# A change to a kernel

A Trainium2 kernel in raw Bass. Each change is traced through the code before it is run; then its result is given, and at the end why.

## The inputs

From the reference program:

~~~python
kernel_name = 'mk_seq_postln_d1_jaxref_r4_a4c088'
~~~

The reference program's inputs, by name, type and shape:

~~~text
L0_attn_hidden_states: float32 [2, 2048, 256]
L0_attn_w_qkv: float32 [1024, 256]
L0_attn_w_gated: float32 [512, 256]
L0_attn_w_proj: float32 [256, 512]
L0_attn_decay: float32 [8]
L0_ffn_w_gate: float32 [704, 256]
L0_ffn_w_up: float32 [704, 256]
L0_ffn_w_down: float32 [256, 704]
~~~

## The kernel

This version passes the check below. Parts that the changes do not touch are left out, as marked.

~~~python
from contextlib import ExitStack
import numpy as np
import concourse.bass as bass
from concourse import mybir
from concourse.alu_op_type import AluOpType as ALU
F32 = mybir.dt.float32
BF16 = mybir.dt.bfloat16
F32R = mybir.dt.float32r
U32 = mybir.dt.uint32
I32 = mybir.dt.int32
ACT = mybir.ActivationFunctionType
AX = mybir.AxisListType
P = 128
BATCH, SEQ, DM = 2, 2048, 256
QK, VD, HEADS = 256, 512, 8
DQ, DV = QK // HEADS, VD // HEADS
FF = 704
BLOCK = 16
KC = DM // P
# ... lines 20 to 22 left out
GROUPS = 2
PER = HEADS // GROUPS
WIN = 2 * QK + 2 * VD
BANK = 512
GU = 2 * FF
GU_TILES = GU // P
VC = VD // P
# ... lines 30 to 38 left out
SIZE_BY, SIZE_FROM = 2.0 ** 22, 1.5 * 2.0 ** 22
H_STEPS = 4
ROOT_A = (8.0 / 3.0) ** 0.2
ROOT_GUESS = 0x5F1FFFF9
ROOT_K = 0.703952253 / ROOT_A
ROOT_C = 0.703952253 * 2.38924456 / ROOT_A
ROOT_1 = -(10.0 / 3.0) / ROOT_A ** 2
ROOT_2 = 5.0 / ROOT_A ** 4
POW_STEPS = 2 + P.bit_length() - 1
POW_PITCH = 264
LOOP_FROM, LOOP_TO = 3, TILES // 2 - 1
PIECES = LOOP_TO - LOOP_FROM
W4 = GU_TILES * DM + KC * FF
PIECE = W4 // PIECES
assert PIECE * PIECES == W4 and PIECE % BLOCK == 0
NORMS = HEADS + 1
ZEROED = 4
LAG = 3
NORM_STEPS = 8
PAIR_STEPS = 10
def slot(h):
    return 2 * (h % PER) + h // PER
def retention_ffn(nc, x_tok, x_feat, w_in, w_proj, w_gu, w_down, decay, tables, eye, pow_dram, out):
    with ExitStack() as ctx:
        def sb(name, shape, dt=F32):
            return ctx.enter_context(nc.sbuf_tensor(name, shape, dt))
        def psum(name, shape):
            return ctx.enter_context(nc.psum_tensor(name, shape, F32))
        def sem(name):
            return ctx.enter_context(nc.semaphore(name))
        turn = psum("turn", [P, BANK])
        wide_banks = psum("wide_banks", [P, 5, BANK])
        proj, score = wide_banks[:, 0:3], wide_banks[:, 3:5]
        row_scores = wide_banks[:, 1:5, 0:GROUPS * P]
        mixed = psum("mixed", [P, BANK])
        upd_y = psum("upd_y", [P, GROUPS * DV + DM])
        upd = upd_y[:, 0:GROUPS * DV].rearrange("p (g v) -> p g v", v=DV)
        y = upd_y[:, GROUPS * DV:]
        ident = sb("ident", [P, P])
        win_hi = sb("win_hi", [P, KC, WIN], F32R)
        win_lo = sb("win_lo", [P, KC, WIN], F32R)
        w4 = sb("w4", [P, W4])
        wgu_hi = sb("wgu_hi", [P, KC, GU], F32R)
        wgu_lo = sb("wgu_lo", [P, KC, GU], F32R)
        powers = sb("powers", [HEADS, POW_PITCH])
        dcol = sb("dcol", [HEADS, 1])
        dq = sb("dq", [P, GROUPS, P])
        shared = sb("shared", [P, 7 * HEADS * P])
        def views(buffer, *shapes):
            parts, at = [], 0
            for shape in shapes:
                size = int(np.prod(shape))
                axes = "abc"[:len(shape)]
                dims = dict(zip(axes, shape))
                flat = buffer[:, at:at + size]
                parts.append(flat if len(shape) == 1 else flat.rearrange(f"p ({' '.join(axes)}) -> p {' '.join(axes)}", **dims))
                at += size
            return parts
        rot, vs, gate, gated, state_bd, ret, dmask = views(
            shared, (2, 2 * QK), (2, VD), (2, VD), (2, VD), (2, GROUPS, PER * DV), (HEADS, P), (HEADS, P))
        xf = sb("xf", [P, 2, KC, P])
        x_hi = sb("x_hi", [P, 2, KC, P], F32R)
# ... lines 101 to 104 left out
        qkT = sb("qkT", [P, 2 * GROUPS, P])
        qdT = sb("qdT", [P, GROUPS, P])
        kd = sb("kd", [P, QK])
        state = sb("state", [P, 2, GROUPS, DV])
        v_mean = sb("v_mean", [P, KC * HEADS])
        stats = sb("stats", [P, 6])
        moments = sb("moments", [P, 2, 1 + NORMS])
        var, root, rsq, fine, poly, rstd = (sb(k, [P, 2, NORMS]) for k in ("var", "root", "rsq", "fine", "poly", "rstd"))
        shift = sb("shift", [P, 2, 1])
        squares = sb("squares", [P, VD])
# ... lines 115 to 121 left out
        def quantiser(name, cols, bufs, **given):
            return {"amax": sb(name + "_amax", [P, cols // BLOCK]), "inv": sb(name + "_inv", [P, cols // BLOCK]),
                    "scale": sb(name + "_scale", [P, bufs, cols // BLOCK]),
                    **{k: given[k] if k in given else sb(name + "_" + k, [P, bufs, cols]) for k in ("unit", "rounder")},
                    "step": sem(name + "_step"), "rounder_ready": sem(name + "_rounder_ready"),
                    "rounded": sem(name + "_rounded"), "ready": sem(name + "_ready")}
# ... lines 128 to 131 left out
        to_state = 2 * (2 * QK + 3 * VD)
        silu, h, hq, resid2, y_out, _, h_unit, h_packed = views(
            shared, (FF,), (FF,), (2, FF), (2, DM), (2, DM), (to_state - 4 * FF - 4 * DM,), (2, FF), (2, FF))
        h_steps, h_size = (h_packed[:, k].bitcast(BF16).rearrange("p (b k) -> p b k", k=FF) for k in range(2))
        (hT_hi, wdown_hi), (hT_lo, wdown_lo) = (
            views(w[:].rearrange("p c n -> p (c n)"), (2, FC * P), (FC, DM)) for w in (win_hi, win_lo))
        h_fp4 = quantiser("h", FF, 2, unit=h_unit, rounder=h_size)
        h_shifted = sem("h_shifted")
        xq = sb("xq", [P, 2, DM])
        xq_hi = sb("xq_hi", [P, 2, KC, P], F32R)
        xq_lo = sb("xq_lo", [P, 2, KC, P], F32R)
        stats2 = sb("stats2", [P, 2, 6])
        moments2 = sb("moments2", [P, 2, 2])
# ... lines 145 to 157 stand in the diff
        v_copied, gate_ready = sem("v_copied"), sem("gate_ready")
        v_mean_ready, v_centred = sem("v_mean_ready"), sem("v_centred")
        cos_done, sin_done, rot_ready = sem("cos_done"), sem("sin_done"), sem("rot_ready")
        turned, qkT_ready, rowtile_done = sem("turned"), sem("qkT_ready"), sem("rowtile_done")
        scores_done, ret_ready = sem("scores_done"), sem("ret_ready")
        qd_ready, kd_ready = sem("qd_ready"), sem("kd_ready")
        out_done, upd_done = sem("out_done"), sem("upd_done")
        state_summed, state_placed = sem("state_summed"), sem("state_placed")
        squared, opened_ready, heads_summed, resid_stats_done, resid_summed = (
            sem(s) for s in ("squared", "opened_ready", "heads_summed", "resid_stats_done", "resid_summed"))
        joint_step = sem("joint_step")
        rstd_ready, joint_ready, gated_ready = sem("rstd_ready"), sem("joint_ready"), sem("gated_ready")
        gated_turned, gatedT_ready, gatedT_lo_ready, y_done = (sem(s) for s in ("gated_turned", "gatedT_ready", "gatedT_lo_ready", "y_done"))
        wproj_hi_ready, wproj_lo_ready = sem("wproj_hi_ready"), sem("wproj_lo_ready")
        resid_done, x1_ready = sem("resid_done"), sem("x1_ready")
        w_turned, w_hi_ready, w_lo_ready = sem("w_turned"), sem("w_hi_ready"), sem("w_lo_ready")
        xT_done, xq_hi_ready, xq_lo_ready = sem("xT_done"), sem("xq_hi_ready"), sem("xq_lo_ready")
        gu_done = [sem(f"gu{j}_done") for j in range(3)]
        silu_done = [sem("silu0_done"), sem("silu1_done")]
        h_done = [sem("h0_done"), sem("h1_done")]
# ... lines 178 to 183 stand in the diff
        out_dram = out.rearrange("b (c p) k -> c b p k", p=P)
        w4_gu = w4[:, 0:GU_TILES * DM].rearrange("p (r k) -> p r k", k=DM)
        w4_down = w4[:, GU_TILES * DM:W4].rearrange("p (r k) -> p r k", k=FF)
        raw, wproj = views(x1[:].rearrange("p t k -> p (t k)"), (KC, WIN), (VC, DM))
        GU_COLS = [(BANK * j, min(BANK, GU - BANK * j)) for j in range(3)]
        G1 = FF - BANK
        U1 = BANK - G1
        GU_GROUPS = [(c, r, min(4, GU_TILES - r)) for c in range(KC) for r in range(0, GU_TILES, 4)]
        W_GROUPS = len(GU_GROUPS) + FC // 2
        W_PARTS = [range(0, 3), range(3, 5), range(5, W_GROUPS)]
        head_cols = lambda t: t.rearrange("p (h v) -> p h v", v=DV)
        x1_flat, steps_flat, scales_flat = (t[:].rearrange("p t k -> p (t k)") for t in (x1, x_steps, x_scales))
        over_blocks = lambda t: t.rearrange("p (b e) -> p b e", e=BLOCK)
        spread = lambda t: t.unsqueeze(2).to_broadcast([P, t.shape[1], BLOCK])
        def need(eng, s, value):
            if not (isinstance(value, int) and value <= 0):
# ... lines 200 to 220 left out
        def valid(n):
            return not isinstance(n, int) or 0 <= n < TILES
        def in_turn(n):
            return valid(n) and valid(n + LAG)
        def weights(n, part):
            return W_PARTS[part] if isinstance(n, int) and n == TILES - 1 else ()
        def resid2_of(n, b):
            return (resid if isinstance(n, int) and n // 2 == TILES // 2 - 2 else resid2)[:, b]
        def z_of(n):
            return (turn if isinstance(n, int) and n == TILES - 1 else mixed)[:, 0:DM]
# ... lines 231 to 234 left out
        def columns(t, n):
            if not isinstance(n, int):
                return t[:, bass.ds((n - 5) * (t.shape[1] // TILES), 2 * (t.shape[1] // TILES))]
# ... lines 238 to 241 left out
        def loads(n, b):
            return 16 * ((n - b) // 2 + 1) if isinstance(n, int) else 8 * (n - b) + 16
        block = ctx.enter_context(nc.Block())
        @block.sync
        def _(sp):
            def load_xf(c, b):
                n = 2 * c + b
                need(sp, x_hi_ready, n - 1)
                need(sp, x_lo_ready, n - 1)
                sp.dma_start(xf[:, b], xf_dram[c, b]).then_inc(ld_xf[b], 16)
            def load_xt(c, b):
                need(sp, resid_done, 2 * c + b - 1)
                sp.dma_start(xt[:, b], xt_dram[c, b]).then_inc(ld_xt[b], 16)
            def load_tab(c):
                need(sp, cos_done, 2 * c)
                need(sp, sin_done, 2 * c)
                sp.dma_start(tab[:], tab_dram[c]).then_inc(ld_tab, 16)
            load_xf(0, 0)
            sp.dma_start(dcol[:], decay.rearrange("(h a) -> h a", a=1)).then_inc(ld_decay, 16)
# ... lines 261 to 279 stand in the diff
            load_tab(1)
            def load_chunk(c):
                load_xf(c + 1, 0)
                load_xf(c + 1, 1)
                load_tab(c + 1)
                for b in range(2):
                    load_xt(c - 1, b)
            load_chunk(1)
            with sp.Fori(2, CHUNKS - 1) as c:
                load_chunk(c)
            for c in (CHUNKS - 2, CHUNKS - 1):
                for b in range(2):
                    load_xt(c, b)
            def store(c, b):
                sp.wait_ge(out_ready, 2 * c + b + 1)
                sp.dma_start(out_dram[c, b], y_out[:, b]).then_inc(stored[b], 16)
            with sp.Fori(0, CHUNKS) as c:
                for b in range(2):
                    store(c, b)
            for b in range(2):
                sp.wait_ge(stored[b], 16 * CHUNKS)
        @block.scalar
        def _(act):
            for j in range(WIN // BANK):
                cols = slice(BANK * j, BANK * (j + 1))
                act.dma_start(raw[:, :, cols], w_in.rearrange("(c p) n -> p c n", p=P)[:, :, cols]).then_inc(ld_win[j], 16)
            def split_x(n, b):
                act.wait_ge(ld_xf[b], loads(n, b))
                need(act, g_done, n - 1)
                act.activation(x_hi[:, b], xf[:, b], ACT.Copy).then_inc(x_hi_ready, 1)
# ... lines 310 to 313 left out
            def round_x_from(n):
                act.wait_ge(x_fp4["step"], FP4_STEPS // 2 * (n - 2))
                part = x_fp4["rounder"][:, 0, 0:width(n)]
                act.activation(part, part, ACT.Copy, bias=ROUNDER_FROM, scale=ROUNDER_BY).then_inc(x_fp4["rounder_ready"], 2)
            def round_w_from(piece):
                act.wait_ge(w_fp4["step"], FP4_STEPS * (piece + 1))
                part = w_fp4["rounder"][:, 0]
                act.activation(part, part, ACT.Copy, bias=ROUNDER_FROM, scale=ROUNDER_BY).then_inc(w_fp4["rounder_ready"], 1)
# ... lines 322 to 333 left out
            def open_gate(n, b):
                act.wait_ge(g_done, n + 1)
                need(act, opened_ready, n - 1)
                act.activation(gate[:, b], proj[:, 2], ACT.Silu).then_inc(gate_ready, 1)
            def square_heads(n):
                act.wait_ge(out_done, n + 1)
                need(act, heads_summed, n)
                act.activation(squares[:], mixed[:], ACT.Square, scale=DV ** -0.5).then_inc(squared, 1)
            def normalise_heads(n, b):
# ... lines 343 to 345 left out
                for k in range(HEADS):
                    cols = slice(DV * k, DV * (k + 1))
                    last = act.activation(gated[:, b, cols], opened[:, b, cols], ACT.Copy, scale=rstd[:, b, 1 + k:2 + k])
# ... lines 349 to 354 left out
            def place_state(n, b):
                act.wait_ge(state_summed, n + 1)
                act.wait_ge(out_done, n + 1)
                for j in range(PER):
                    rows = slice(DQ * j, DQ * (j + 1))
                    last = act.activation(state_bd[rows, b, :, DV * j:DV * (j + 1)], state[rows, b], ACT.Copy)
                last.then_inc(state_placed, 1)
            def body(n, b, piece):
# ... lines 363 to 366 left out
                if valid(n + 2) and not (isinstance(n, int) and n < 0):
                    split_x(n + 2, b)
# ... lines 369 to 378 left out
                if b == 1 and tiles_of(n - 1):
                    round_x_from(n - 1)
                if valid(n + 1):
                    copy_v(n + 1, 1 - b)
                if isinstance(n, int) and n == 0:
                    act.wait_ge(ld_proj, 16)
                    act.activation(wproj_hi[:], wproj, ACT.Copy).then_inc(wproj_hi_ready, 1)
                if valid(n):
                    square_heads(n)
                for group in weights(n, 1):
                    turn_weights(group)
                if b == 0 and tiles_of(n):
# ... lines 391 to 404 stand in the diff
                    c, r, m = GU_GROUPS[group]
                    act.activation(wgu_hi[:, c, P * r:P * (r + m)], proj[:, group % 3, 0:P * m], ACT.Copy).then_inc(w_hi_ready, 1)
                    return
                c = 2 * (group - len(GU_GROUPS))
                src = proj[:, group % 3]
                old = DM if c + 2 == FC else BANK
                act.activation(wdown_hi[:, c:c + 2].rearrange("p c n -> p (c n)")[:, 0:old], src[:, 0:old], ACT.Copy).then_inc(w_hi_ready, 1)
                if old < BANK:
                    act.activation(wdown_hi[F_OLD:P, c + 1], src[F_OLD:P, old:BANK], ACT.Copy).then_inc(w_hi_ready, 1)
            def split_xq(n, b):
                act.wait_ge(xT_done, n + 1)
                need(act, gu_done[2], n - 1)
                need(act, xq_lo_ready, n)
                act.activation(xq_hi[:, b].rearrange("p c t -> p (c t)"), turn[:, 0:DM], ACT.Copy).then_inc(xq_hi_ready, 1)
            def open_ffn(n, part):
                act.wait_ge(gu_done[part], n + 1)
                need(act, h_done[1], n)
                cols = (0, BANK) if part == 0 else (BANK, FF)
                act.activation(silu[:, cols[0]:cols[1]], proj[:, part, 0:cols[1] - cols[0]], ACT.Silu).then_inc(silu_done[part], 1)
            def split_h(n, b):
                act.wait_ge(hT_done, n + 1)
                need(act, z_done, n - 1)
                act.activation(hT_hi[:, b, 0:BANK], score[:, 0], ACT.Copy)
                act.activation(hT_hi[:, b, BANK:], score[:, 1, 0:FC * P - BANK], ACT.Copy).then_inc(hT_hi_ready, 1)
# ... lines 429 to 449 left out
                if n < 2:
                    normalise_heads(TILES - 2 + n, n)
                if n == 0:
                    norm_x1(TILES)
                elif n == 2:
                    round_x_from(TILES)
                elif n == 4:
                    norm_x1(TILES + 2)
                elif n == 6:
                    round_x_from(TILES + 2)
                    norm_x1(TILES + 4)
                    round_x_from(TILES + 4)
            both_loops(act, body, ffn_body, finish)
        @block.vector
        def _(dve):
            dve.memset(powers[:], 0.0).then_inc(zeroed, 1)
            dve.memset(state[:], 0.0).then_inc(zeroed, 1)
            dve.memset(state_bd[:], 0.0).then_inc(zeroed, 1)
            dve.memset(moments[:], 1.0).then_inc(zeroed, 1)
            dve.memset(w_fp4["scale"][:], 0.0).then_inc(w_fp4["ready"], 1)
            dve.wait_ge(zeroed, ZEROED)
            dve.memset(powers[:, P:P + 1], 1.0).then_inc(pow_step, 1)
            dve.wait_ge(ld_decay, 16)
            dve.tensor_copy(powers[:, P + 1:P + 2], dcol[:]).then_inc(pow_step, 1)
            m, steps = 1, 2
            while m < P:
                dve.wait_ge(pow_step, steps)
                dve.tensor_scalar(powers[:, P + 1 + m:P + 1 + 2 * m], powers[:, P + 1:P + 1 + m], powers[:, P + m:P + m + 1],
                                  None, ALU.mult).then_inc(pow_step, 1)
                m, steps = 2 * m, steps + 1
            def rotate_products(n, b):
# ... lines 481 to 484 left out
                by = lambda f: tab[:, f].unsqueeze(2).to_broadcast([P, 2, 2, PAIRS])
                dve.tensor_tensor(qk_cos[:], fresh, by(0), ALU.mult).then_inc(cos_done, 1)
                dve.tensor_tensor(fresh, fresh, by(1), ALU.mult).then_inc(sin_done, 1)
            def rotate_sum(n, b):
                dve.wait_ge(cos_done, n + 1)
                dve.wait_ge(sin_done, n + 1)
                need(dve, turned, n - 1)
                need(dve, kd_ready, n - 1)
                half = rot[:, b].rearrange("p (w h o e) -> p w h o e", w=2, h=HEADS, o=2)
                qk_sin = proj[:, 0].rearrange("p (w o j) -> p w o j", w=2, o=2)
                part = lambda t, o: t[:, :, o].rearrange("p w (h e) -> p w h e", h=HEADS)
                dve.tensor_tensor(half[:, :, :, 0], part(qk_cos, 0), part(qk_sin, 1), ALU.subtract)
                dve.tensor_tensor(half[:, :, :, 1], part(qk_cos, 1), part(qk_sin, 0), ALU.add).then_inc(rot_ready, 1)
# ... lines 498 to 511 stand in the diff
            def add_resid(n, b):
                dve.wait_ge(y_done, n + 1)
                dve.wait_ge(ld_xt[b], loads(n, b))
                need(dve, x1_ready, n - 1)
                dve.tensor_tensor(resid[:, b], y, xt[:, b], ALU.add).then_inc(resid_done, 1)
            def resid_stats(n, b):
                dve.wait_ge(resid_done, n + 1)
                dve.bn_stats(stats[:], resid[:, b]).then_inc(resid_stats_done, 1)
            def apply_gate(n, b):
                dve.wait_ge(squared, n + 1)
                dve.wait_ge(gate_ready, n + 1)
                need(dve, gated_ready, n - 1)
                dve.tensor_tensor(opened[:, b], mixed[:], gate[:, b], ALU.mult).then_inc(opened_ready, 1)
            def sum_squares(n, b):
# ... lines 526 to 528 left out
                dve.tensor_reduce(moments[:, b, 2:2 + HEADS], head_cols(squares[:]), AX.X, ALU.add).then_inc(heads_summed, 1)
            def resid_moments(n, b):
                dve.bn_aggr(moments[:, b, 0:2], stats[:]).then_inc(resid_summed, 1)
# ... lines 532 to 534 left out
            def sum_state(n, b):
# ... lines 536 to 538 left out
                for g in range(GROUPS):
                    last = dve.scalar_tensor_tensor(state[:, b, g], state[:, b, g], dq[:, g, P - 1:P], upd[:, g], ALU.mult, ALU.add)
# ... lines 541 to 545 left out
            def joint_var(n):
                if valid(n - 2):
                    dve.wait_ge(heads_summed, n)
                need(dve, resid_summed, n - 3 if not isinstance(n, int) else min(n - 3, TILES))
                dve.tensor_scalar(columns_of(n, var[:]), columns_of(n, moments[:, :, 1:1 + NORMS]), EPS, None, ALU.add).then_inc(joint_step, 1)
# ... lines 551 to 577 left out
            def joint_root(n):
                dve.wait_ge(joint_step, joint_done(n) + 8)
                need(dve, gated_ready, n - 2 if not isinstance(n, int) else min(n - 2, TILES))
# ... lines 581 to 583 left out
            def joint_shift(n):
                dve.wait_ge(rstd_ready, n)
                dve.scalar_tensor_tensor(shift[:], moments[:, :, 0:1], -1.0, rstd[:, :, 0:1], ALU.mult, ALU.mult).then_inc(joint_ready, 2)
            def x_max(n):
                dve.wait_ge(x1_ready, n - 3 if not isinstance(n, int) else min(n - 3, TILES))
                at = slice(0, width(n) // BLOCK)
# ... lines 590 to 593 left out
            def x_scale(n):
                at = slice(0, width(n) // BLOCK)
# ... lines 596 to 599 left out
            def x_inverse(n):
                at = slice(0, width(n) // BLOCK)
# ... lines 602 to 612 left out
            def w_src(piece):
                return over_blocks(w4[:, bass.ds(piece * PIECE, PIECE)])
# ... lines 615 to 648 left out
            def h_round(n, b):
                need(dve, h_fp4["ready"], n - 1)
                dve.wait_ge(h_shifted, n + 1)
                dve.scalar_tensor_tensor(h_steps[:, b], h_size[:, b], SIZE_FROM, h_unit[:, b], ALU.max, ALU.subtract).then_inc(h_fp4["rounded"], 1)
            def body(n, b, piece):
# ... lines 654 to 693 left out
                    rotate_sum(n + 1, 1 - b)
                if w and b == 0:
                    w_max(piece)
                if valid(n):
                    apply_gate(n, b)
                for group in weights(n, 1):
                    turn_weights(group)
                if in_turn(n - LAG):
                    add_resid(n - LAG, 1 - b)
                    resid_stats(n - LAG, 1 - b)
                if valid(n):
                    sum_squares(n, b)
                if in_turn(n - LAG):
                    resid_moments(n - LAG, b)
                if b == 0 and tiles_of(n):
                    x_max(n)
                if isinstance(n, int) and n == 0:
                    dve.wait_ge(wproj_hi_ready, 1)
                    dve.tensor_tensor(wproj_lo[:], wproj, wproj_hi[:].bitcast(F32), ALU.subtract).then_inc(wproj_lo_ready, 1)
                if isinstance(n, int) and n == 2 * LOOP_FROM - 1:
                    dve.wait_ge(ld_w4, 32)
                for group in weights(n, 2):
# ... lines 716 to 721 stand in the diff
            for c in range(KC):
# ... lines 723 to 732 stand in the diff
                    c, r, m = GU_GROUPS[group]
                    cols = slice(P * r, P * (r + m))
                    dve.tensor_tensor(wgu_lo[:, c, cols], proj[:, group % 3, 0:P * m], wgu_hi[:, c, cols].bitcast(F32),
                                      ALU.subtract).then_inc(w_lo_ready, 1)
                    return
                c = 2 * (group - len(GU_GROUPS))
                src = proj[:, group % 3]
                old = DM if c + 2 == FC else BANK
                flat = lambda t: t[:, c:c + 2].rearrange("p c n -> p (c n)")[:, 0:old]
                last = dve.tensor_tensor(flat(wdown_lo), src[:, 0:old], flat(wdown_hi).bitcast(F32), ALU.subtract)
                if old < BANK:
                    dve.tensor_tensor(wdown_lo[F_OLD:P, c + 1], src[F_OLD:P, old:BANK], wdown_hi[F_OLD:P, c + 1].bitcast(F32), ALU.subtract)
                    for part in (wdown_hi, wdown_lo):
                        last = dve.memset(part[0:F_OLD, c + 1].bitcast(F32), 0.0)
                last.then_inc(w_lo_ready, 1)
            def split_h0(n, b):
                dve.wait_ge(hT_hi_ready, n + 1)
                need(dve, z_done, n - 1)
                dve.tensor_tensor(hT_lo[:, b, 0:BANK], score[:, 0], hT_hi[:, b, 0:BANK].bitcast(F32), ALU.subtract)
            def split_h1(n, b):
                dve.tensor_tensor(hT_lo[:, b, BANK:], score[:, 1, 0:FC * P - BANK], hT_hi[:, b, BANK:].bitcast(F32),
                                  ALU.subtract).then_inc(hT_lo_ready, 1)
            def add_out(n, b):
                dve.wait_ge(z_done, n + 1)
                if isinstance(n, int) and n == 0:
                    dve.wait_ge(x1_ready, TILES - LAG)
                if not (isinstance(n, int) and n >= TILES - 4):
# ... lines 760 to 803 left out
            def split_xq(n, b):
                dve.wait_ge(xq_hi_ready, n + 1)
                dve.tensor_tensor(xq_lo[:, b].rearrange("p c t -> p (c t)"), turn[:, 0:DM],
                                  xq_hi[:, b].rearrange("p c t -> p (c t)").bitcast(F32), ALU.subtract).then_inc(xq_lo_ready, 1)
            def gate_up0(n):
# ... lines 809 to 811 left out
                dve.tensor_tensor(h[:, 0:U1], proj[:, 1, G1:BANK], silu[:, 0:U1], ALU.mult).then_inc(h_done[0], 1)
# ... lines 813 to 815 left out
            def split_gated(n):
                dve.wait_ge(gatedT_ready, n + 1)
                need(dve, y_done, n)
                dve.tensor_tensor(gatedT_lo[:], turn[:], gatedT_hi[:].bitcast(F32), ALU.subtract).then_inc(gatedT_lo_ready, 1)
            def ffn_body(n, b):
# ... lines 821 to 824 left out
                if early and not (isinstance(n, int) and n == TILES + 3):
# ... lines 826 to 879 left out
                if isinstance(n, int) and n == TILES + 2:
# ... lines 881 to 914 left out
                    joint_chain(TILES + 2)
                elif n == 5:
                    x_max(TILES + 2)
                    quantise_x(TILES + 2)
                    joint_chain(TILES + 4)
                elif n == 6:
                    x_max(TILES + 4)
                    quantise_x(TILES + 4)
            both_loops(dve, body, ffn_body, finish)
        @block.gpsimd
        def _(pool):
            def decay_k(n, b):
# ... lines 927 to 933 stand in the diff
                                              rot[:, b, QK + P * g:QK + P * (g + 1)].rearrange("p (j d) -> p j d", d=DQ),
                                              weight[:, g].unsqueeze(2).to_broadcast([P, PER, DQ]), ALU.mult)
                last.then_inc(kd_ready, 1)
            def round_x1(n):
                unit, rounder = (x_fp4[k][:, 0, 0:width(n)] for k in ("unit", "rounder"))
                pool.wait_ge(x_fp4["rounder_ready"], n - 2)
                pool.tensor_tensor(unit, unit, rounder, ALU.add).then_inc(x_fp4["rounded"], 2)
                pool.wait_ge(x_fp4["rounded"], n - 2)
                pool.tensor_tensor(columns(steps_flat, n), unit, rounder, ALU.subtract).then_inc(x_fp4["ready"], 2)
            def split_x(n, b):
                pool.wait_ge(x_hi_ready, n + 1)
                need(pool, g_done, n - 1)
                pool.tensor_tensor(x_lo[:, b], xf[:, b], x_hi[:, b].bitcast(F32), ALU.subtract).then_inc(x_lo_ready, 1)
            def round_w4(piece):
                unit, rounder = w_fp4["unit"][:, 0], w_fp4["rounder"][:, 0]
                pool.wait_ge(w_fp4["rounder_ready"], piece + 1)
                pool.tensor_tensor(unit, unit, rounder, ALU.add).then_inc(w_fp4["rounded"], 1)
                pool.wait_ge(w_fp4["rounded"], 2 * piece + 1)
                pool.tensor_tensor(unit, unit, rounder, ALU.subtract).then_inc(w_fp4["rounded"], 1)
                pool.wait_ge(w_fp4["rounded"], 2 * piece + 2)
                pool.tensor_tensor(over_blocks(w4[:, bass.ds(piece * PIECE, PIECE)]), over_blocks(unit), spread(w_fp4["scale"][:, 0]),
                                   ALU.mult).then_inc(w_fp4["ready"], 1)
            def body(n, b, piece):
                if carried(n):
                    decay_k(n, b)
                if valid(n + 2) and not (isinstance(n, int) and n < 0):
                    split_x(n + 2, b)
                if piece is not None and b == 1:
# ... lines 962 to 968 stand in the diff
                need(pool, xT_done, n - 1)
                pool.tensor_tensor(over_blocks(xq[:, b]), over_blocks(x_steps[:, n]), spread(x_scales[:, n]), ALU.mult).then_inc(xq_ready, 1)
            def rescale_h(n, b):
                need(pool, hT_done, n - 1)
                pool.wait_ge(h_fp4["rounded"], n + 1)
                pool.tensor_tensor(over_blocks(hq[:, b]), over_blocks(h_steps[:, b]), spread(h_fp4["scale"][:, b]), ALU.mult).then_inc(h_fp4["ready"], 1)
            def ffn_body(n, b):
                if valid(n + 2):
                    rescale_x(n + 2, b)
                if valid(n - 1):
                    rescale_h(n - 1, 1 - b)
            def finish(n):
                if n == 2:
                    round_x1(TILES)
                elif n == 6:
                    round_x1(TILES + 2)
                    round_x1(TILES + 4)
            both_loops(pool, body, ffn_body, finish)
        @block.tensor
        def _(pe):
            def accumulate(dst, parts):
                for k, (lhs, rhs) in enumerate(parts):
                    last = pe.matmul(dst, lhs, rhs, start=k == 0, stop=k == len(parts) - 1)
                return last
            def wide(dst, lhs_hi, lhs_lo, rhs_hi, rhs_lo, cols):
                return accumulate(dst, [(lhs[:, c], rhs[:, c, cols]) for lhs, rhs in
# ... lines 995 to 1001 stand in the diff
                need(pe, rot_ready, n)
                project(n, b, 0, qk_done)
            def project_v(n, b):
                need(pe, v_copied, n)
                need(pe, ret_ready, n)
                project(n, b, 1, v_done)
            def project_gate(n, b):
                need(pe, gate_ready, n)
                need(pe, ret_ready, n)
                project(n, b, 2, g_done)
            def turn_qk(n, b):
                pe.wait_ge(rot_ready, n + 1)
                need(pe, gatedT_lo_ready, n - LAG)
                for m in range(2 * GROUPS):
                    last = pe.transpose(turn[:, P * m:P * (m + 1)], rot[:, b, P * m:P * (m + 1)], ident[:])
                last.then_inc(turned, 1)
            def scores(n):
                pe.wait_ge(qkT_ready, n + 1)
                pe.wait_ge(v_copied, n + 1)
                pe.wait_ge(gate_ready, n + 1)
                need(pe, ret_ready, n)
                for g in range(GROUPS):
                    for j in range(PER):
                        rows = slice(DQ * j, DQ * (j + 1))
                        last = pe.matmul(row_scores[:, j, P * g:P * (g + 1)], qkT[rows, GROUPS + g], qkT[rows, g], start=True, stop=True)
                last.then_inc(scores_done, 1)
            def cross(n, b):
                pe.wait_ge(qd_ready, n + 1)
                need(pe, state_placed, n - 1)
                need(pe, opened_ready, n)
                for g in range(GROUPS):
                    pe.matmul(mixed[:, PER * DV * g:PER * DV * (g + 1)], qdT[:, g], state_bd[:, b, g],
                              start=g == 0, stop=False, skip_group_check=True)
            def mix(n, b):
                pe.wait_ge(ret_ready, n + 1)
                for k in range(HEADS):
                    last = pe.matmul(mixed[:, DV * k:DV * (k + 1)], ret[:, slot(k)], vs[:, b, DV * k:DV * (k + 1)],
                                     start=False, stop=k == HEADS - 1, skip_group_check=True)
                last.then_inc(out_done, 1)
            def update(n, b):
# ... lines 1042 to 1045 left out
                for g in range(GROUPS):
                    for j in range(PER):
                        k = PER * g + j
                        last = pe.matmul(upd[DQ * j:DQ * (j + 1), g], kd[:, DQ * k:DQ * (k + 1)], vs[:, b, DV * k:DV * (k + 1)],
                                         start=True, stop=True)
                last.then_inc(upd_done, 1)
            def turn_gated(n, b):
                pe.wait_ge(gated_ready, n + 1)
                if isinstance(n, int) and n >= TILES - LAG:
# ... lines 1055 to 1060 left out
            def project_out(n):
                pe.wait_ge(gatedT_lo_ready, n + 1)
                if isinstance(n, int) and n == 0:
                    pe.wait_ge(wproj_lo_ready, 1)
                need(pe, resid_done, n)
                pe.wait_ge(state_summed, n + LAG + 1 if not isinstance(n, int) else min(n + LAG + 1, TILES - BATCH))
                accumulate(y, [(t[:, P * c:P * (c + 1)], w[:, c]) for t, w in
                               ((gatedT_hi, wproj_hi), (gatedT_hi, wproj_lo), (gatedT_lo, wproj_hi)) for c in range(VC)]).then_inc(y_done, 1)
            def body(n, b, piece):
                if valid(n):
                    turn_qk(n, b)
                if valid(n + 1):
                    project_qk(n + 1, 1 - b)
                if valid(n):
                    scores(n)
                if in_turn(n - LAG):
                    turn_gated(n - LAG, 1 - b)
                if carried(n):
                    update(n, b)
                if valid(n):
# ... lines 1081 to 1086 stand in the diff
                    mix(n, b)
                for group in weights(n, 1):
# ... lines 1089 to 1095 stand in the diff
            pe.wait_ge(ld_const, 16)
            def turn_weights(group):
                if group == 0:
                    pe.wait_ge(w_fp4["ready"], PIECES + 1)
                    for left in (rot_ready, v_copied, gate_ready, ret_ready):
                        pe.wait_ge(left, TILES)
                need(pe, w_lo_ready, group - 2)
                if group < len(GU_GROUPS):
                    c, r, count = GU_GROUPS[group]
                    for m in range(count):
                        last = pe.transpose(proj[:, group % 3, P * m:P * (m + 1)], w4_gu[:, r + m, P * c:P * (c + 1)], ident[:])
                else:
                    c = 2 * (group - len(GU_GROUPS))
                    for m in range(2):
                        for r in range(KC):
                            last = pe.transpose(proj[:, group % 3, DM * m + P * r:DM * m + P * (r + 1)],
                                                w4_down[:, r, F_AT[c + m]:F_AT[c + m] + P], ident[:])
                last.then_inc(w_turned, 1)
            def gate_up(n, b, j):
                lo, width = GU_COLS[j]
                if j == 0:
                    pe.wait_ge(xq_lo_ready, n + 1)
                    if isinstance(n, int) and n == 0:
                        pe.wait_ge(w_lo_ready, W_GROUPS)
                need(pe, silu_done[0] if j == 0 else h_done[0] if j == 1 else h_done[1], n)
                wide(proj[:, j, 0:width], xq_hi[:, b], xq_lo[:, b], wgu_hi, wgu_lo, slice(lo, lo + width)).then_inc(gu_done[j], 1)
            def turn_h(n, b):
                pe.wait_ge(h_fp4["ready"], n + 1)
                need(pe, hT_lo_ready, n)
                for c in range(FC):
                    last = pe.transpose(score[:, c // 4, P * (c % 4):P * (c % 4 + 1)], hq[:, b, F_AT[c]:F_AT[c] + P], ident[:])
                last.then_inc(hT_done, 1)
            def turn_xq(n, b):
                pe.wait_ge(xq_ready, n + 1)
                if isinstance(n, int) and n <= LAG:
# ... lines 1131 to 1135 left out
            def down(n, b):
                pe.wait_ge(hT_lo_ready, n + 1)
                if not (isinstance(n, int) and n == TILES - 1):
# ... lines 1139 to 1159 left out
def xpos_tables():
# ... lines 1161 to 1166 left out
    by = (scale * DQ ** -0.5, 1.0 / scale)
    return np.stack([np.stack([f(angle) * s for s in by], 1) for f in (np.cos, np.sin)], 1).astype(np.float32)
def kernel(L0_attn_hidden_states, L0_attn_w_qkv, L0_attn_w_gated, L0_attn_w_proj, L0_attn_decay,
# ... lines 1170 to 1175 left out
    ins = {
# ... lines 1177 to 1182 left out
        "decay": np.asarray(L0_attn_decay),
# ... lines 1184 to 1189 left out
    pow_dram = nc.dram_tensor("pow_dram", (HEADS, P, POW_PITCH), F32, kind="Internal").ap()
    out = nc.dram_tensor("out", x.shape, F32, kind="ExternalOutput").ap()
    retention_ffn(nc, *args, pow_dram, out)
    r = run_bass_kernel_spmd(nc, [{f"in_{k}": v for k, v in ins.items()}], core_ids=[0])
    return r.results[0]["out"]
~~~

## The check

Each version is built for the chip and then run in the instruction-level simulator with its race detector on. The run must end, and the outputs must be finite and agree with the reference within bounds. A version can fail by a data race, a semaphore race, a deadlock, NaN or inf, wrong values, a read of memory that it has not written, or a refusal by the build. The simulator fills memory that was never written with NaN and refuses most reads of bytes that still belong to an earlier tile.

## Change 1, to the kernel above

~~~diff
--- before.py
+++ after.py
@@ -145,13 +145,13 @@
         pair = {k: sb(k + "2", [P, 2]) for k in ("var", "root", "rsq", "fine", "poly", "rstd", "shift")}
         ld_const, ld_proj, ld_w4, ld_decay = (sem(s) for s in ("ld_const", "ld_proj", "ld_w4", "ld_decay"))
         ld_win = [sem(f"ld_win{j}") for j in range(WIN // BANK)]
-        pow_saved, ld_mask = sem("pow_saved"), sem("ld_mask")
+        pow_saved, ld_mask, ld_dq = sem("pow_saved"), sem("ld_mask"), sem("ld_dq")
         ld_xf = [sem("ld_xf0"), sem("ld_xf1")]
         ld_xt = [sem("ld_xt0"), sem("ld_xt1")]
         ld_tab = sem("ld_tab")
         stored = [sem("stored0"), sem("stored1")]
         zeroed = sem("zeroed")
-        win_hi_ready, win_lo_ready = sem("win_hi_ready"), sem("win_lo_ready")
+        win_hi_ready, win_lo_ready = sem("win_hi_ready"), [sem(f"win_lo{j}_ready") for j in range(WIN // BANK)]
         pow_step = sem("pow_step")
         x_hi_ready, x_lo_ready = sem("x_hi_ready"), sem("x_lo_ready")
         qk_done, v_done, g_done = sem("qk_done"), sem("v_done"), sem("g_done")
@@ -178,6 +178,7 @@
         hT_done, hT_hi_ready, hT_lo_ready, z_done = sem("hT_done"), sem("hT_hi_ready"), sem("hT_lo_ready"), sem("z_done")
         resid2_done, stats2_done, pair_step = sem("resid2_done"), sem("stats2_done"), sem("pair_step")
         pair_ready, out_ready, xq_ready = sem("pair_ready"), sem("out_ready"), sem("xq_ready")
+        pow_rows = bass.AP(tensor=pow_dram.tensor, offset=0, ap=[[P * POW_PITCH, HEADS], [1, POW_PITCH]])
         xt_dram = x_tok.rearrange("b (c p) k -> c b p k", p=P)
         xf_dram = x_feat.rearrange("b (k p) (c t) -> c b p k t", p=P, t=P)
         tab_dram = tables.rearrange("(c p) f w j -> c p f w j", p=P)
@@ -261,19 +262,19 @@
             load_xf(0, 1)
             load_tab(0)
             sp.dma_start(ident[:], eye).then_inc(ld_const, 16)
+            load_xf(1, 0)
             sp.wait_ge(pow_step, POW_STEPS)
-            sp.dma_start(pow_dram, powers[:].unsqueeze(1).to_broadcast([HEADS, P, POW_PITCH])).then_inc(pow_saved, 16)
-            load_xf(1, 0)
-            load_xf(1, 1)
+            sp.dma_start(pow_rows, powers[:]).then_inc(pow_saved, 16)
             sp.wait_ge(pow_saved, 16)
-            for g in range(GROUPS):
-                src = bass.AP(tensor=pow_dram.tensor, offset=g * PER * P * POW_PITCH + P,
-                             ap=[[POW_PITCH - 1, P], [P * POW_PITCH, PER], [1, P]])
-                sp.dma_start(dmask[:].rearrange("p (j g) t -> p j g t", g=GROUPS)[:, :, g, :], src).then_inc(ld_mask, 16)
             for j in range(PER):
                 src = bass.AP(tensor=pow_dram.tensor, offset=j * P * POW_PITCH + P + 1,
                              ap=[[0, DQ], [PER * P * POW_PITCH, GROUPS], [1, P]])
-                sp.dma_start(dq[DQ * j:DQ * (j + 1)], src).then_inc(ld_mask, 16)
+                sp.dma_start(dq[DQ * j:DQ * (j + 1)], src).then_inc(ld_dq, 16)
+            for g in range(GROUPS):
+                src = bass.AP(tensor=pow_dram.tensor, offset=g * PER * P * POW_PITCH + P,
+                             ap=[[-1, P], [P * POW_PITCH, PER], [1, P]])
+                sp.dma_start(dmask[:].rearrange("p (j g) t -> p j g t", g=GROUPS)[:, :, g, :], src).then_inc(ld_mask, 16)
+            load_xf(1, 1)
             sp.dma_start(wproj[:], w_proj.rearrange("(c p) n -> p c n", p=P)).then_inc(ld_proj, 16)
             sp.dma_start(w4_gu, w_gu.rearrange("(r p) k -> p r k", p=P)).then_inc(ld_w4, 16)
             sp.dma_start(w4_down, w_down.rearrange("(r p) k -> p r k", p=P)).then_inc(ld_w4, 16)
@@ -391,14 +392,16 @@
                     norm_x1(n)
                 for group in weights(n, 2):
                     turn_weights(group)
+            act.wait_ge(zeroed, ZEROED)
+            act.activation(squares[:, 0:1], moments[:, 0, 0:1], ACT.Silu)
             split_x(0, 0)
-            for j in range(WIN // BANK):
+            for j in (0, 2, 1):
                 cols = slice(BANK * j, BANK * (j + 1))
                 act.wait_ge(ld_win[j], 16)
                 if j == 1:
+                    split_x(1, 1)
                     act.wait_ge(v_centred, 1)
                 act.activation(win_hi[:, :, cols], raw[:, :, cols], ACT.Copy).then_inc(win_hi_ready, 1)
-            split_x(1, 1)
             def turn_weights(group):
                 act.wait_ge(w_turned, group + 1)
                 if group < len(GU_GROUPS):
@@ -498,14 +501,14 @@
             def decay_q(n):
                 dve.wait_ge(qkT_ready, n + 1)
                 if isinstance(n, int) and n == 0:
-                    dve.wait_ge(ld_mask, 16 * (GROUPS + PER))
+                    dve.wait_ge(ld_dq, 16 * PER)
                 need(dve, out_done, n)
                 dve.tensor_tensor(qdT[:].rearrange("p g t -> p (g t)"), turn[:, 0:GROUPS * P],
                                   dq[:].rearrange("p g t -> p (g t)"), ALU.mult).then_inc(qd_ready, 1)
             def decay_scores(n):
                 dve.wait_ge(scores_done, n + 1)
                 if isinstance(n, int) and n == 0:
-                    dve.wait_ge(ld_mask, 16 * (GROUPS + PER))
+                    dve.wait_ge(ld_mask, 16 * GROUPS)
                 need(dve, out_done, n)
                 dve.tensor_tensor(ret[:].rearrange("p (j g) t -> p j (g t)", g=GROUPS), row_scores,
                                   dmask[:].rearrange("p (j g) t -> p j (g t)", g=GROUPS), ALU.mult).then_inc(ret_ready, 1)
@@ -716,6 +719,11 @@
                     turn_weights(group)
             v_cols = raw[:, :, BANK:BANK + VD].rearrange("p c (h v) -> p c h v", v=DV)
             per_head = v_mean[:].rearrange("p (c h) -> p c h", c=KC)
+            def split_win(part, order):
+                cols = slice(BANK * part, BANK * (part + 1))
+                dve.wait_ge(win_hi_ready, order + 1)
+                dve.tensor_tensor(win_lo[:, :, cols], raw[:, :, cols], win_hi[:, :, cols].bitcast(F32), ALU.subtract).then_inc(win_lo_ready[part], 1)
+            split_win(0, 0)
             dve.wait_ge(ld_win[1], 16)
             dve.tensor_reduce(per_head, v_cols, AX.X, ALU.add).then_inc(v_mean_ready, 1)
             dve.wait_ge(v_mean_ready, 1)
@@ -723,10 +731,7 @@
                 last = dve.scalar_tensor_tensor(v_cols[:, c], per_head[:, c].unsqueeze(2).to_broadcast([P, HEADS, DV]), -1.0 / DV,
                                                 v_cols[:, c], ALU.mult, ALU.add)
             last.then_inc(v_centred, 1)
-            for j in range(WIN // BANK):
-                cols = slice(BANK * j, BANK * (j + 1))
-                dve.wait_ge(win_hi_ready, j + 1)
-                dve.tensor_tensor(win_lo[:, :, cols], raw[:, :, cols], win_hi[:, :, cols].bitcast(F32), ALU.subtract).then_inc(win_lo_ready, 1)
+            split_win(1, 2)
             def turn_weights(group):
                 dve.wait_ge(w_hi_ready, group + 1 + (group == W_GROUPS - 1))
                 if group < len(GU_GROUPS):
@@ -927,7 +932,7 @@
                 pool.wait_ge(rot_ready, n + 1)
                 need(pool, upd_done, n)
                 if isinstance(n, int) and n == 0:
-                    pool.wait_ge(ld_mask, 16 * (GROUPS + PER))
+                    pool.wait_ge(ld_mask, 16 * GROUPS)
                 weight = dmask[:, :, P - 1].rearrange("p (j g) -> p g j", g=GROUPS)
                 for g in range(GROUPS):
                     last = pool.tensor_tensor(kd[:, P * g:P * (g + 1)].rearrange("p (j d) -> p j d", d=DQ),
@@ -962,7 +967,12 @@
                     round_w4(piece)
                 if b == 1 and tiles_of(n - 1):
                     round_x1(n - 1)
+            def split_win_gate():
+                cols = slice(2 * BANK, WIN)
+                pool.wait_ge(win_hi_ready, 2)
+                pool.tensor_tensor(win_lo[:, :, cols], raw[:, :, cols], win_hi[:, :, cols].bitcast(F32), ALU.subtract).then_inc(win_lo_ready[2], 1)
             split_x(0, 0)
+            split_win_gate()
             split_x(1, 1)
             def rescale_x(n, b):
                 pool.wait_ge(x_fp4["ready"], n + 2 + b)
@@ -995,7 +1005,7 @@
                                         ((lhs_hi, rhs_hi), (lhs_hi, rhs_lo), (lhs_lo, rhs_hi)) for c in range(KC)])
             def project(n, b, part, done):
                 if isinstance(n, int) and n == 0:
-                    pe.wait_ge(win_lo_ready, part + 1)
+                    pe.wait_ge(win_lo_ready[part], 1)
                 wide(proj[:, part], x_hi[:, b], x_lo[:, b], win_hi, win_lo, slice(BANK * part, BANK * (part + 1))).then_inc(done, 1)
             def project_qk(n, b):
                 pe.wait_ge(x_lo_ready, n + 1)
@@ -1081,6 +1091,8 @@
                     cross(n, b)
                 for group in weights(n, 0):
                     turn_weights(group)
+                if isinstance(n, int) and n == -1:
+                    project_gate(n + 1, 1 - b)
                 if valid(n + 1):
                     project_v(n + 1, 1 - b)
                 if valid(n):
@@ -1089,7 +1101,7 @@
                     turn_weights(group)
                 if in_turn(n - LAG):
                     project_out(n - LAG)
-                if valid(n + 1):
+                if valid(n + 1) and not (isinstance(n, int) and n == -1):
                     project_gate(n + 1, 1 - b)
                 for group in weights(n, 2):
                     turn_weights(group)
~~~

### Trace

1. Hunks in order.
 - Semaphores: `ld_dq` is added and `win_lo_ready` becomes a list of three.
 - `pow_rows`: an AP over `pow_dram`, 8 rows of 264 at pitch P*264.
 - SP: `load_xf(1, 0)` moves ahead of the `pow_step` wait. Only row 0 per head is saved. The `dq` loads come first on `ld_dq`, the `dmask` loads use step -1, and `load_xf(1, 1)` follows them.
 - ACT: a `zeroed` wait, a one-column Silu into `squares`, window order 0, 2, 1, and `split_x(1, 1)` inside j == 1.
 - DVE: `decay_q` waits `ld_dq`, `decay_scores` waits `ld_mask` 32, `split_win(0, 0)` precedes the centring and `split_win(1, 2)` follows it.
 - Pool: `decay_k` waits 32, and `split_win_gate` writes `win_lo` columns 1024..1535.
 - PE: `project` waits `win_lo_ready[part]`, and in body(-1) `project_gate(0)` precedes `project_v(0)`.

2. Semaphore space. Three semaphores are added. The Trainium skill gives 256 per core, and the printed declarations are far below that. The names `win_lo0_ready` to `win_lo2_ready` and `ld_dq` are distinct. The printed uses of `win_lo_ready` are two increments on DVE, one on Pool and the PE wait, all indexed.

3. Does the one-row save still give the mask its values? The old partition p read row p at column P + p*(264-1) - p*264 + t = 128 - p + t, and every row was a copy. The new source has offset g*4*P*264 + 128 and step -1, so it reads row 0 at 128 - p + t. For p = 0 that is 128..255; for p = 127 it is 1..128. The lowest address is 1 in head 0 and the highest column is 255, below 264. `powers` has zeros in 0..127, one at 128, and powers from 129 to 256 after 9 steps (2 plus m = 1..64), and POW_STEPS = 2 + 8 - 1 = 9. The heads step by P*264, matching `pow_rows`. Values are identical and only row 0 is touched.

4. `dq` source: offset j*P*264 + 129, partition step 0, group step 4*P*264, columns 129..256. That is row 0 of heads j and j + 4, all written. Both sides of the save have shape [8, 264], and `sp.wait_ge(pow_saved, 16)` stands before either set of reads. A negative step on the DRAM side is the one unusual operand: it is a leading step on the source, not an SBUF partition step. The Trainium skill does not say a DRAM step must be positive, so legality stays a small residual risk.

5. Counts. `ld_dq` gets four DMAs, total 64, and the wait is 16 * PER = 64. `ld_mask` gets two, total 32, and the waits are 16 * GROUPS = 32. Each wait asks for the full total, so partial completions of different DMAs cannot satisfy it.

6. Does any reader lose its wait? `dmask` is read by `decay_scores` on DVE and `decay_k` on Pool; each waits 32 itself at n = 0. `dq` is read by `decay_q` (waits 64) and by `sum_state` on DVE. The place of `sum_state(0)` relative to `decay_q(0)` in the DVE body is left out. It is an update at the end of a tile, and `decay_q` reads `turn`, whose next transposes come early; nothing printed suggests it precedes `decay_q`.

7. SP ordering and deadlock. `load_xf(1, 0)` has n = 2 and needs `x_hi_ready` 1 and `x_lo_ready` 1. Those come from `split_x(0, 0)` on ACT and Pool, which need `ld_xf[0]` 16 (first on SP) and `zeroed` 4, given by four DVE memsets that wait on nothing. `dcol` and `ident` are issued before it, so DVE reaches `pow_step` 9. `load_xf(1, 1)` needs both counts at 2.

8. ACT trip by trip: j = 0 takes `win_hi_ready` to 1, and j = 2 takes it to 2. Then j = 1 runs `split_x(1, 1)` (`ld_xf[1]` 16, already issued), waits `v_centred`, and takes it to 3. DVE `split_win(0, 0)` waits 1, then centres after `ld_win[1]`, then `split_win(1, 2)` waits 3. Pool waits 2. Each count names the right columns, since ACT alone increments. Pool's `split_x(1, 1)` follows its gate split, and neither needs a later SP DMA. No cycle.

9. Gate split on Pool: operands are SBUF fp32 and F32R, columns 1024..1535 of WIN = 1536, the same form as Pool's `x_lo` subtraction, with no PSUM. `raw` is loaded before, because ACT waited `ld_win[2]` before its increment to 2. `raw` aliases `x1`, which is overwritten later by ACT; Pool's completion goes through `win_lo_ready[2]`, PE's gate and `g_done`, which ACT waits for in `open_gate(0)` long before any x1 tile.

10. Dummy Silu: `moments[:, 0, 0:1]` is 1.0 after `zeroed` 4. DVE first overwrites that column in `resid_moments(0)`, which depends through `y_done` and `gated` on later ACT work, and ACT is strict FIFO. The `squares` column is rewritten wholly by `square_heads` on the same engine before DVE reads it.

11. Does the reversed PE order break the meaning of `g_done`? `split_x(n)` needs `g_done` n - 1, which used to imply that every projection of tile n - 2 had read `x_hi`. Now `g_done` 1 arrives before `project_v(0)` has read `x_hi[:, 0]` and `x_lo[:, 0]`. ACT's `split_x(2, 0)` in body(0) waits `g_done` 1 only, by that line. This would be a WAR race if nothing else ordered it.

12. ACT's body(-1) runs `copy_v(n + 1, 1 - b)`, that is `copy_v(0, 0)`, before body(0). Its wait line is left out, but it copies what `project_v` accumulates under `v_done`, and its consumer semaphore is `v_copied`; reading the PE result requires that completion. Thus ACT is past `project_v(0)` when `split_x(2, 0)` starts. Pool's `split_x(2, 0)` waits `x_hi_ready` 3, which comes after it. For tile 1 onward the gate is last again, so the old meaning holds.

13. PSUM: the gate writes `proj[:, 2]` and v writes `proj[:, 1]`, separate banks. ACT may read bank 2 of `proj` during v's matmuls without a bank collision. `scores(0)` still waits `v_copied` and `gate_ready`. Body(-1) issues the gate once; the later call is excluded by `n == -1`, so `g_done` rises once per tile. The gate reads x after `project_qk(0)` waited `x_lo_ready` 1.

14. Weighing: the riskiest new access is the rewrite of `x_hi[:, 0]` for tile 2 behind an early `g_done`, closed by `copy_v(n + 1, 1 - b)` standing earlier on ACT. The next is the step -1 DRAM source, which stays within columns 1..255 of written rows. No fault remains on the printed lines, so the forecast is a pass.

Verdict before the run: it passes the check (chance of passing: 86 in 100).

### Result

The version was refused by the build.

~~~text
ValueError: I-67: neuron-cc cannot compile the DMA traced at kernel.py:276. Its source access pattern on pow_dram is [[-1, 128], [33792, 4], [1, 128]] ([step, count] in elements, after Bass reshaped it to match the other side), starting at element 128. Dim 0 has a step of -1, and only a later dim may step backwards through DRAM. Issue one DMA for each step of dim 0, or copy in forward order and reorder afterwards (a matmul with a flipped identity reverses the partitions of finite values).
  line 1205, in kernel: r = run_bass_kernel_spmd(nc, [{f"in_{k}": v for k, v in ins.items()}], core_ids=[0])
~~~

## Trying a fix

The build refuses the `dmask` load's source on `pow_dram`, `[[-1, 128], [33792, 4], [1, 128]]` from element 128: 33792 is `P * POW_PITCH` and 128 is the offset at g = 0. Dim 0 is the partition walk, and `ap=[[-1, P]` makes it step backwards. Step 4 named this legality risk but let it stand. g = 1 uses the same pattern. The old `POW_PITCH - 1` = 263 reaches the same values in row p, but `pow_rows` now fills only row 0 of each head. One repair is to supply a forward step over written rows. Saving rows 1 to 127 after the `dq` loads are issued keeps the short save and the early `dq`; the mask loads then wait for both saves.

~~~diff
--- before.py
+++ after.py
@@ -271,7 +271,9 @@
                              ap=[[0, DQ], [PER * P * POW_PITCH, GROUPS], [1, P]])
                 sp.dma_start(dq[DQ * j:DQ * (j + 1)], src).then_inc(ld_dq, 16)
+            sp.dma_start(pow_dram[:, 1:P], powers[:].unsqueeze(1).to_broadcast([HEADS, P - 1, POW_PITCH])).then_inc(pow_saved, 16)
+            sp.wait_ge(pow_saved, 32)
             for g in range(GROUPS):
                 src = bass.AP(tensor=pow_dram.tensor, offset=g * PER * P * POW_PITCH + P,
-                             ap=[[-1, P], [P * POW_PITCH, PER], [1, P]])
+                             ap=[[POW_PITCH - 1, P], [P * POW_PITCH, PER], [1, P]])
                 sp.dma_start(dmask[:].rearrange("p (j g) t -> p j g t", g=GROUPS)[:, :, g, :], src).then_inc(ld_mask, 16)
             load_xf(1, 1)
~~~

Partition p reads row p at columns 128 - p + t, within 1 to 255, and every row is written before `pow_saved` reaches 32. The second save is issued only after the wait for 16, so neither total can be met by a mixture. It writes rows 1 to 127, while the `dq` loads read row 0. The first refusal may have hidden a race: `sum_state` reading `dq` rests on a left-out place after `decay_q`. That and the early gate projection are the remaining risks. Chance of passing: 86 in 100.

The patched version passed the check.

The build accepts the forward source and the check passes, so the patch cures the fault for the check; the patched version was not run on a chip. It keeps the early `dq` loads, the separate counts and the reordered window work. It gives up the single-row save: rows 1 to 127 are written again, and the mask loads wait for that second save. The `sum_state` risk was a guess at left-out lines; no run tested it alone.

## Why change 1 failed

The rule comes from the build's message: in a DMA's source pattern on DRAM, dim 0 may not step backwards; only a later dim may. Before the change, the 128 saved copies of each head's row protected these lines: every partition moved one copy on and one column back, a net forward step through DRAM. The values and bounds of the refused pattern were right; the direction of its leading dim was the fault.

On a chip. The build refuses this version, so no program exists and nothing reaches a chip.

The trace in hindsight. Step 4 went wrong. It met the deciding operand, "A negative step on the DRAM side is the one unusual operand: it is a leading step on the source, not an SBUF partition step", and then left it as "a small residual risk", although nothing it cited showed that the build accepts such a step. Step 3's values and bounds hold on recount, but say nothing of whether the pattern builds. Step 14 ranked this operand second and cleared it by those same bounds, so its sentence "No fault remains on the printed lines" is false. Step 10 also names the wrong first overwriter: `resid_moments(n - LAG, b)` takes the `b` of body(n), which is 1 for tile 0, so `moments[:, 0, 0:1]` is first overwritten for tile 1, one tile later; its conclusion stands.

The printed diff already showed the clue: `[POW_PITCH - 1, P]` over 128 broadcast copies in DRAM looks wasteful unless a forward leading step is wanted, and the change dropped both together. The refusal came before any run, so it does not test step 12's answer to the race of step 11. The patched version keeps the early gate projection and passed with the race detector on, which agrees with that answer.

To carry over. When a DMA's source pattern on DRAM has a negative step, check which dim carries it: the build refuses a backward step in dim 0, taken after Bass has reshaped the pattern, however well the bounds and values agree, while a later dim may step backwards.
